# A change to a kernel

A Trainium2 kernel in raw Bass. Each change is traced through the code before it is run; then its result is given, and at the end why.

## The inputs

The reference program's inputs, by name, type and shape:

~~~text
x: float32 [16, 512, 128]
adj: float32 [512, 512]
L0_gnn_alpha_train: float32 [512]
L0_gnn_w: float32 [128, 128]
L0_gnn_d: float32 [128]
L0_gnn_fc_in_w: float32 [128, 128]
L0_gnn_fc_in_b: float32 [128]
L1_gnn_Wg0: float32 [128, 128]
L1_gnn_bg0: float32 [128]
L1_gnn_Wg1: float32 [128, 128]
L1_gnn_bg1: float32 [128]
L1_gnn_Wih: float32 [4, 512, 128]
L1_gnn_Whh: float32 [4, 512, 128]
L1_gnn_bih: float32 [4, 512]
L1_gnn_bhh: float32 [4, 512]
L2_gnn_W1: float32 [256, 128]
L2_gnn_b1: float32 [256]
L2_gnn_g1: float32 [256]
L2_gnn_be1: float32 [256]
L2_gnn_W2: float32 [128, 256]
L2_gnn_b2: float32 [128]
L2_gnn_g2: float32 [128]
L2_gnn_be2: float32 [128]
L3_gnn_W_lin: float32 [128, 128]
L3_gnn_W_val: float32 [128, 128]
L3_gnn_a: float32 [4, 32]
L3_gnn_W_out: float32 [128, 128]
L3_gnn_src: int32 [256]
L3_gnn_dst: int32 [256]
~~~

## The kernel

This version passes the check below. Parts that the changes do not touch are left out, as marked.

~~~python
import math
from contextlib import ExitStack
import concourse.bass as bass
from concourse import mybir
ALU = mybir.AluOpType
ACT = mybir.ActivationFunctionType
AX = mybir.AxisListType
F32 = mybir.dt.float32
F32R = mybir.dt.float32r
I32 = mybir.dt.int32
P = 128
EPS = 1e-5
N_STEPS = 8
DT = 1.0 / N_STEPS
BABY = 3
NCO = N_STEPS + 1
MAX_SKIP = 4
QB = 4
# ... lines 19 to 23 left out
def wait(eng, sem, value):
    if not isinstance(value, int) or value > 0:
        eng.wait_ge(sem, value)
def peeled(eng, n, step):
    step(0, n == 1)
    if n > 2:
        with eng.Fori(1, n - 1) as i:
            step(i, False)
    if n > 1:
        step(n - 1, True)
# ... lines 34 to 39 left out
def product(pe, out, lhs, rhs, start=True, stop=True):
    pe.matmul(out, lhs[0], rhs[0], start=start, stop=False)
    pe.matmul(out, lhs[0], rhs[1], start=False, stop=False)
    return pe.matmul(out, lhs[1], rhs[0], start=False, stop=stop)
def low_part(eng, out, full, high):
    return eng.tensor_tensor(out, full, high.bitcast(F32), ALU.subtract)
def allocators(nc, ctx):
    def sb(name, shape, dt=F32):
        return ctx.enter_context(nc.sbuf_tensor(name, shape, dt))
    def sem(name):
        return ctx.enter_context(nc.semaphore(name))
    return sb, sem
def phase_operators(nc, sh, d):
    C, D, N = sh.C, sh.D, sh.N
    with ExitStack() as ctx:
        sb, sem = allocators(nc, ctx)
# ... lines 56 to 66 left out
        L = sb("L", [P, C, N])
# ... lines 68 to 71 left out
        NI = NCO // BABY
        bsel = sb("bsel", [P, NCO, BABY])
        V = sb("V", [BABY, NI, D])
        U = sb("U", [P, C, BABY])
# ... lines 76 to 82 left out
        NE = sh.NE
        K = NE // P
# ... lines 85 to 103 left out
        ones = sb("ones", [P, P])
# ... lines 105 to 109 left out
        names = ("w_in", "fc_in", "a_in", "small_in", "x_in", "idn", "memsets", "pe_tile", "dve_tile",
                 "hi_done", "gate_done", "l_done", "lh_done", "ll_done", "own", "bsel_done", "eh_done", "e_done",
                 "u_done", "ss_done", "i_in", "iota_done", "perm_done", "g_done", "deg_done",
                 "dinv_done", "diag_done")
        S = {n: sem(n) for n in names}
# ... lines 115 to 117 left out
        at = {n: i for i, n in enumerate(order)}
        his = [n for n in order if n[:2] in ("LT", "L2", "L3", "B2", "T'")]
        def bank(name):
            return sh.psum[:, at[name] % 8, :]
# ... lines 122 to 197 left out
            def link(ins):
                chain[0] += 1
                ins.then_inc(S["own"], 1)
                dve.wait_ge(S["own"], chain[0])
# ... lines 202 to 224 left out
            def split(name):
                dve.wait_ge(S["hi_done"], his.index(name) + 1)
                r, j = node_power(name)
                low_part(dve, sh.LT[r][1][:, j, :], bank(name), sh.LT[r][0][:, j, :]).then_inc(S["dve_tile"], 1)
# ... lines 229 to 338 left out
            tile("S")
            dve.tensor_tensor(bt[:, 1, :], bank("S"), b01[:, 0, :], ALU.add).then_inc(S["dve_tile"], 1)
# ... lines 341 to 464 left out
def norm_scales(pool, sh, n, stats, work, mean, rstd, own, before, shift, free=None):
# ... lines 466 to 468 left out
    def link(k, ins):
        ins.then_inc(own, 1)
        pool.wait_ge(own, before + k)
# ... lines 472 to 489 left out
        self.sh = sh
# ... lines 491 to 494 left out
        self.scale = sb("nscale", [P, self.rows])
        self.shift = sb("nshift", [P, self.rows])
        self.own = sem("norm_own")
# ... lines 498 to 504 left out
    def scales(self, pool, g, own, before, free=None):
# ... lines 506 to 508 left out
        scale, shift = other or (self.scale, self.shift)
        C = self.sh.C
# ... lines 511 to 522 left out
        scale, shift = other or (self.scale, self.shift)
        C = self.sh.C
# ... lines 525 to 529 left out
def take_over(nc, sh, later):
    C, D, N, NB, J, NE = sh.C, sh.D, sh.N, sh.NB, sh.J, sh.NE
    bn = {}
    at = [-(-sh.region // 32) * 32]
    def room(name, shape, dt=F32, offset=None):
        t = nc.alloc_sbuf_tensor_at("z_" + name, shape, dt, offset=at[0] if offset is None else offset)
        if offset is None:
            at[0] += -(-4 * math.prod(shape[1:]) // 32) * 32
        return t
    row = J * N * 4
    first = later - (NB - QB) * row
    sh.ss = room("ss", [P, 2, NE])
    masks = at[0]
# ... lines 543 to 551 stand in the diff
    sh.free_from = at[0]
    bn["drow"] = room("drow", [P, N])
# ... lines 554 to 562 left out
    sh.free_to = first
    sh.hidden = room("hidden", [P, NB, J, N], offset=first)
# ... lines 565 to 568 left out
    sh.outputs_at = later + QB * row
    return bn
def phase_main(nc, sh, d):
    C, D, N, NB = sh.C, sh.D, sh.N, sh.NB
    NQ = NB // QB
    I, F, G, O = range(4)
# ... lines 575 to 581 stand in the diff
        XSl = sb("XSl", [P, 2, C, D], F32R)
        yh = sb("yh", [P, BABY, N], F32R)
        yl = sb("yl", [P, BABY, N], F32R)
        B2h = sb("B2h", [P, C, 2, D], F32R)
        B2l = sb("B2l", [P, C, 2, D], F32R)
        B1 = sb("B1", [P, C, 2, D])
        later = nc.sbuf_base
# ... lines 589 to 591 left out
        H1 = sb("Hodd", [P, QB, N])
        gates = sb("gates", [P, 4, N])
# ... lines 594 to 596 left out
        bi = sb("bi", [P, MAX_SKIP, 4])
        bh = sb("bh", [P, MAX_SKIP, 4])
        gbias = sb("gbias", [P, MAX_SKIP, 4])
# ... lines 600 to 603 left out
        J, K = sh.J, sh.NE // P
# ... lines 605 to 607 left out
        ych, ycl = yh, yl
# ... lines 609 to 611 left out
                    for t in (B2h, B2l))
# ... lines 613 to 619 stand in the diff
        rs = sh.rs
# ... lines 621 to 630 left out
        S = {n: sem("m_" + n) for n in names}
# ... lines 632 to 664 left out
        def taps(q, b):
            return [("xt", q, b)] + [("y", q, b, r, c) for r in (1, 2) for c in range(C)]
        def back(q, b):
            return [("b", q, b, c) for c in range(C)] + [("xb", q, b)]
        def giant(kind, q, a):
            return [(kind, q, a, j) for j in (0, 1)] + ([("th", q, a)] if kind == "t" else [])
# ... lines 671 to 678 left out
        def split(q, j):
            return [("xs", q, j)]
# ... lines 681 to 693 left out
            return [("a", n, c) for c in range(C)]
# ... lines 695 to 701 stand in the diff
            setup, merged = iter(adjacency()), []
            begin_ = parts.index(mix(NQ - 1, 2, 0))
# ... lines 704 to 709 left out
        def batch_norm():
            parts = [[("io",)]]
# ... lines 712 to 715 left out
        def flat(parts):
            return [item for part in parts for item in part]
# ... lines 718 to 725 stand in the diff
            rest = rest[rest.index(giant("t", 0, 1)) + 1:]
# ... lines 727 to 730 left out
            parts.append(list(late))
            return [item for item in flat(parts) if item is not None] + [("H", 0, 0)]
# ... lines 733 to 739 stand in the diff
        EVACUATED = ("xt", "b", "t", "s", "v", "r", "at", "wt", "w")
# ... lines 741 to 777 left out
        ring, high = {}, {}
        for item_ in order:
            kind_ = item_[0]
# ... lines 781 to 784 left out
            elif kind_ in ("y", "c") and item_[4] == C - 1:
                name_ = item_[:4]
# ... lines 787 to 793 stand in the diff
        def mixed(q, b, layer):
            return mixes.index(("c", q, b, layer)) % BABY
        def bank(n):
            return sh.psum[:, 4 + n % 4, :]
# ... lines 798 to 818 left out
            return slice(n, n + 2)
# ... lines 820 to 827 stand in the diff
            sp.dma_start(wih[:, :, :].rearrange("p k (g h) -> p k g h", g=4),
                         d["L1_gnn_Wih"].rearrange("k (g p) h -> p k g h", p=P)).then_inc(S["w_in"], 16)
# ... lines 830 to 886 left out
        def _(pe):
# ... lines 888 to 959 left out
            def conv_weigh(q, b, layer):
                n, m = ring["v", q, b, layer], mixed(q, b, layer)
                pe.wait_ge(S["ring_free"], ring["c", q, b, layer] + 1)
                if layer == 0 and q == 0 and b == 0:
                    pe.wait_ge(S["wg_done"], 1)
                begin(n)
# ... lines 966 to 975 stand in the diff
                pe.wait_ge(S["h_done"], HF * q + HF - 1 + b // 2)
                begin(n)
                for j in range(C):
                    cols = slice(j * P, (j + 1) * P)
# ... lines 980 to 1074 left out
        def _(act):
# ... lines 1076 to 1130 left out
            def lstm(q, k):
# ... lines 1132 to 1135 left out
                for gate in gates_of(t):
# ... lines 1137 to 1143 left out
                    act.activation(gates[:, gate, 0:n], sh.psum[:, gate, 0:n],
                                   ACT.Tanh if gate == G else ACT.Sigmoid,
                                   bias=gbias[:, p_ - 1, gate:gate + 1]).then_inc(gate_act[gate], 1)
# ... lines 1147 to 1151 left out
            def split_z(n):
# ... lines 1153 to 1159 left out
                act.activation(bn["XZh"][:, n % 2, :, :], sh.X[:, :, n, :], ACT.Copy).then_inc(S["xz_hi"], 1)
# ... lines 1161 to 1171 stand in the diff
                act.activation(bn["GHh"][:, b % 2, :], bank(ring["a", b]), ACT.Copy).then_inc(S["ring_hi"], 1)
            def widened_out(b, j):
                n = ring["w", b, j]
                act.wait_ge(S["ring_mm"], n + 1)
                if b == 0 and j == 0:
# ... lines 1177 to 1189 stand in the diff
                    taps_high(*at, 0)
# ... lines 1191 to 1194 left out
                elif kind == "th":
# ... lines 1196 to 1202 stand in the diff
                elif kind == "xz":
# ... lines 1204 to 1211 stand in the diff
                    widened_out(*at)
# ... lines 1213 to 1219 left out
        def _(dve):
# ... lines 1221 to 1240 left out
                dve.tensor_tensor(xb, bank(ring[name])[:, 0:D], xb, ALU.add).then_inc(S["ring_free"], 1)
            def giant(q, a, j):
                n = ring["t", q, a, j]
                dve.wait_ge(S["ring_mm"], n + 1)
                old = B1[:, chunks(j), :, :]
                dve.tensor_tensor(old, by_pair(bank(n)), old, ALU.add).then_inc(S["ring_free"], 1)
# ... lines 1247 to 1252 left out
                dve.tensor_tensor(xs, by_pair(bank(n)), xs, ALU.add).then_inc(S["ring_free"], 1)
            own = [0]
            def link(ins):
                own[0] += 1
                ins.then_inc(S["n_own"], 1)
                dve.wait_ge(S["n_own"], own[0])
# ... lines 1259 to 1274 left out
            def first_variances(q, a):
                n = QB * q + 2 * a
                wait(dve, S["x1_done"], n)
                variances(slice(C * n, C * (n + 2)), n1work).then_inc(S["var1_done"], 1)
            def first_shifts(q, a):
# ... lines 1280 to 1290 stand in the diff
                if layer == 0:
                    dve.tensor_tensor(us[b % 2], bank(n).rearrange("p (c d) -> p c d", c=C), RB0[:, :, :], ALU.add)\
                        .then_inc(S["ring_free"], 1)
                else:
                    hb = H[q % 2][:, b, :]
                    dve.tensor_tensor(hb, bank(n), RB1[:, :], ALU.add).then_inc(S["ring_free"], 1)
# ... lines 1297 to 1308 left out
            def second_stats(q, b):
                dve.wait_ge(S["ring_free"], ring["r", q, b] + 1)
                ins = norm.take_stats(dve, QB * q + b)
                if any(q == q_ and b + 1 == b1 for q_, _, b1 in norms):
                    link(ins)
# ... lines 1314 to 1327 left out
                    ins = dve.scalar_tensor_tensor(bn["own"][:, j, :], sh.ident[:, :], sh.dinv[:, j:j + 1],
                                                   bn["drow"][:, j * P:(j + 1) * P], ALU.mult, ALU.mult)
                ins.then_inc(S["own_done"], 1)
            def adjacency_scaled(j):
# ... lines 1332 to 1340 left out
                dve.tensor_tensor(diagonal, diagonal, bn["own"][:, j, :], ALU.add).then_inc(S["ah_done"], 1)
            def adjacency_low(j):
# ... lines 1343 to 1353 stand in the diff
                    .then_inc(S["ring_free"], 1)
            def widened_stats(b, j):
                dve.wait_ge(S["ring_hi"], high["w", b, j] + 1)
# ... lines 1357 to 1383 left out
            def hidden(q, k):
# ... lines 1385 to 1391 left out
                else:
                    done = HS * q + hs_before(k) + 1
                    dve.tensor_tensor(go, go, tcs[:, 0:n], ALU.mult).then_inc(S["c_own2"], 1)
                    dve.wait_ge(S["c_own2"], 2 * done - 1)
# ... lines 1396 to 1419 stand in the diff
                    taps_low(*at[:3])
# ... lines 1421 to 1429 left out
                    first_variances(*at)
# ... lines 1431 to 1437 stand in the diff
                    conv_relu(*at)
# ... lines 1439 to 1444 left out
                elif kind == "sh2":
# ... lines 1446 to 1459 stand in the diff
                    widened_stats(*at)
# ... lines 1461 to 1527 left out
def phase_batchnorm(nc, sh, d):
    C, D, N, NB = sh.C, sh.D, sh.N, sh.NB
    NP, NQ = NB // 2, NB // QB
# ... lines 1531 to 1550 stand in the diff
        def xb(b):
            return sh.X[:, :, bass.ds(b, 1), :].rearrange("p c o d -> p c (o d)")
# ... lines 1553 to 1555 left out
        def _(pe):
# ... lines 1557 to 1569 stand in the diff
                    n = QB * i + b
                    pe.wait_ge(S["z_done"], n + 1)
                    wait(pe, S["z_add"], n - QB + 1)
                    for c in range(C):
                        cols = slice(c * P, (c + 1) * P)
                        ins = pe.transpose(sh.psum[:, b, cols], tmp[:, b, cols], sh.ident[:, :])
                    ins.then_inc(S["z_mm"], 1)
            peeled(pe, NQ, second)
# ... lines 1578 to 1597 stand in the diff
                               bias=bsh[:, J:J + 1], scale=bsc[:, J:J + 1]).then_inc(S["z_done"], 1)
            def third(i, last):
                for b in range(QB):
                    if not last:
                        z(QB * (i + 1) + b, b)
                    if not isinstance(i, int) or i > 0:
                        if b == 0:
                            act.wait_ge(S["rstd_done"], i)
# ... lines 1606 to 1613 stand in the diff
            peeled(act, NQ, third)
        @block.vector
        def _(dve):
            chain = [0]
            def link(ins):
                chain[0] += 1
                ins.then_inc(S["own"], 1)
                dve.wait_ge(S["own"], chain[0])
            def batch_norm(js, k):
# ... lines 1623 to 1627 left out
                cols = slice(js[0], js[-1] + 1)
# ... lines 1629 to 1633 left out
            def second_stats(n):
                dve.wait_ge(S["o_out"], n + 1)
                dve.bn_stats(st2[:, 0, bass.ds(n, 1), :], O2[:, bass.ds(n, 1), :]).then_inc(S["ost_done"], 1)
# ... lines 1637 to 1650 stand in the diff
            def third(i, last):
# ... lines 1652 to 1657 left out
                if not isinstance(i, int) or i > 0:
                    dve.wait_ge(S["rstd_done"], i)
                    for b in range(QB):
                        ins = norm.apply_on_dve(dve, QB * (i - 1) + b, b, range(C - 1, C))
# ... lines 1662 to 1669 stand in the diff
            third_stats(NB - 1)
        @block.gpsimd
        def _(pool):
            def batch_norm(cols, k):
                pool.wait_ge(S["bmv_done"], k + 1)
                n = cols.stop - cols.start
                pool.tensor_tensor(bsc[:, cols], bmv[:, cols, 1], sh.const[:, sh.EPS, 0:n], ALU.add).then_inc(S["bve"], 1)
# ... lines 1677 to 1690 stand in the diff
                    wait(pool, S["x_done"], QB * g)
                    wait(pool, S["xd_done"], g)
                pool.wait_ge(S["stat_done"], QB * (g + 1))
# ... lines 1694 to 1696 left out
def phase_attention(nc, sh, d, out):
    C, D, N, NB = sh.C, sh.D, sh.N, sh.NB
    NE = d["L3_gnn_src"].shape[0]
    K = NE // P
    NH, DH = d["L3_gnn_a"].shape
    NQ, NP = NB // QB, NB // 2
    R = QB * NH
    with ExitStack() as ctx:
        sb, sem = allocators(nc, ctx)
        ss, lg = sh.ss, sh.lg
        GZ, GsT, WT = sh.GZ, sh.GsT, sh.aWT
# ... lines 1708 to 1711 left out
        acol = sb("acol", [P, 1])
# ... lines 1713 to 1721 stand in the diff
        s1 = sb("s1", [R, QB, NE])
        s2 = sb("s2", [R, QB, NE])
        inverse = sb("inverse", [P, NQ * K * R])
        aT = sb("aT", [P, K, NB, NH])
        va = sb("va", [P, QB, K, D])
        vah = sb("vah", [P, QB, K, D], F32R)
        val = sb("val", [P, QB, K, D], F32R)
# ... lines 1729 to 1737 stand in the diff
        block = ctx.enter_context(nc.Block())
# ... lines 1739 to 1801 left out
        def _(act):
            for s in (0, 1):
                act.activation(by_chunk(XH[:, s, :]), xb(s), ACT.Copy).then_inc(S["xh_done"], 1)
            def split_x(b, s):
                act.activation(by_chunk(XH[:, s, :]), xb(b), ACT.Copy).then_inc(S["xh_done"], 1)
            def gather(g, h, last):
# ... lines 1808 to 1824 stand in the diff
            def gather_quad(g, last):
# ... lines 1826 to 1833 left out
            peeled(act, NQ, gather_quad)
# ... lines 1835 to 1841 stand in the diff
                    act.wait_ge(S["va_done"], n + 1)
                    wait(act, S["y_mm"], n - QB + 1)
                    act.activation(vah[:, b, :, :], va[:, b, :, :], ACT.Copy).then_inc(S["va_hi"], 1)
# ... lines 1845 to 1859 left out
        def _(dve):
            chain = [0]
            def link(ins):
                chain[0] += 1
                ins.then_inc(S["own"], 1)
                dve.wait_ge(S["own"], chain[0])
# ... lines 1866 to 1884 left out
            def softmax_steps(part):
# ... lines 1886 to 1899 left out
                def spread_sums():
                    then(dve.tensor_tensor_scan(flat(sco)[:, ::-1], flat(pr)[:, ::-1], flat(s1)[:, ::-1], 0.0,
                                                ALU.add, ALU.max))
# ... lines 1903 to 1919 stand in the diff
# ... lines 1920 to 1934 left out
            dve.tensor_tensor(aT[:, :, :, :].rearrange("p k (q b) h -> p k q (b h)", q=NQ),
                              sh.psum[:, 5, 0:NQ * K * R].rearrange("p (k q r) -> p k q r", k=K, q=NQ),
                              inverse[:, :].rearrange("p (k q r) -> p k q r", k=K, q=NQ), ALU.mult)\
                .then_inc(S["at_done"], 1)
# ... lines 1939 to 1947 stand in the diff
            def out_stats(n):
                dve.wait_ge(S["o_add"], n + 1)
                norm.take_stats(dve, n).then_inc(S["stat_done"], 1)
            def attend(i, last):
                for b in range(QB):
# ... lines 1953 to 1966 stand in the diff
# ... lines 1967 to 1970 left out
        def _(pe):
            def gather_quad(g, last):
                for h in (0, 1):
                    n = QB * g + 2 * h
                    for s in (0, 1):
                        pe.wait_ge(S["xl_done"], n + s + 1)
                        for c in range(C):
                            cols = slice(c * D, (c + 1) * D)
                            for part in (XH, XL):
# ... lines 1980 to 1994 stand in the diff
                    if isinstance(g, int) and n == 0:
                        pe.wait_ge(S["wide_done"], 1)
# ... lines 1997 to 2002 left out
            for part, quads in enumerate(QUADS):
                for bk, rows, ready, count in ((5, s2, "ex_done", part + 1), (6, sco, "soft", 4 * (part + 1))):
                    pe.wait_ge(S[ready], count)
                    for k in range(K):
                        for q in range(quads.start, quads.stop):
                            at = (k * NQ + q) * R
                            ins = pe.transpose(sh.psum[:, bk, at:at + R], rows[:, q, k * P:(k + 1) * P],
# ... lines 2010 to 2027 stand in the diff
                                            start=(k == 0 and part is vah), stop=(k == K - 1 and part is val))
                    ins.then_inc(S["y_mm"], 1)
# ... lines 2030 to 2035 left out
    sh = Shared()
    sh.NB, sh.N, sh.D = d["x"].shape
    sh.C = sh.N // P
# ... lines 2039 to 2041 left out
        sb, sem = allocators(nc, ctx)
        sh.X = sb("X", [P, sh.C, sh.NB, sh.D])
        sh.ident = sb("ident", [P, P])
        sh.HALF, sh.PER_D, sh.QUARTER, sh.EPS, sh.ROOT, sh.MINUS, sh.ONE = range(7)
        sh.const_values = (0.5, 1.0 / sh.D, 0.25, EPS, -0.5, -1.0, 1.0)
        sh.const = sb("const", [P, len(sh.const_values), sh.C * QB])
        sh.psum = ctx.enter_context(nc.psum_tensor("psum", [P, 8, 512], F32))
        sh.norm = NormBuffers(sb, sem, sh)
        sh.A = sb("A", [P, sh.C, sh.N])
        sh.NE = d["L3_gnn_src"].shape[0]
        assert sh.NE % P == 0 and 2 * sh.NE == sh.N
        sh.R = QB * d["L3_gnn_a"].shape[0]
        sh.dinv = sb("dinv", [P, sh.C])
        sh.rs = sb("rs", [P, sh.C])
        sh.ioc = sb("ioc", [P, sh.C])
        sh.edges = nc.dram_tensor("edges", (1, 2 * sh.NE), F32, kind="Internal").ap()
        sh.degrees = nc.dram_tensor("degrees", (1, sh.N), F32, kind="Internal").ap()
        sh.sc = sb("sc", [P, sh.NE // P])
        sh.lg = sb("lg", [sh.R, sh.NE])
        sh.J = d["L2_gnn_W1"].shape[0] // P
        sh.region = nc.sbuf_base
# ... lines 2063 to 2091 left out
~~~

## The check

Each version is built for the chip and then run in the instruction-level simulator with its race detector on. The run must end, and the outputs must be finite and agree with the reference within bounds. A version can fail by a data race, a semaphore race, a deadlock, NaN or inf, wrong values, a read of memory that it has not written, or a refusal by the build. The simulator fills memory that was never written with NaN and refuses most reads of bytes that still belong to an earlier tile. The race detector takes semaphore waits and drains, with what follows from them, as order. Queue order serves between TensorE's matmuls and transposes, except in the row-tile case below; on another engine it does not order a compute instruction's write after an earlier compute instruction's read, whatever the distance. It also counts as data races, when nothing orders them, two engines on one PSUM bank and 32-partition quadrant, reads included; two matmuls from different row tiles of one tiling mode into one bank and quadrant; and two Pool instructions in which different Q7 cores both read or both write the same 16 partitions, the cores being counted from each operand's start partition. A wait on an engine's compute instruction covers its earlier compute instructions. Most reads of SBUF or PSUM bytes last written under another tensor's name are refused, padding included.

## Change 1, to the kernel above

~~~diff
--- before.py
+++ after.py
@@ -543,9 +543,10 @@
     sh.GZ = room("GZ", [P, C, 2, NE], F32R)
     weights = at[0]
     sh.GsT = room("GsT", [P, NE // P, N], F32R)
-    sh.aWT = (room("aWTh", [P, 3, P], F32R), room("aWTl", [P, 3, P], F32R))
+    sh.aWT = room("aWT", [P, 3, P])
     sh.kept = at[0]
-    sh.WT = (room("WTh", [P, 2 * J, P], F32R), room("WTl", [P, 2 * J, P], F32R))
+    sh.WT = (room("WTh", [P, J, P], F32R), room("WTl", [P, J, P], F32R))
+    sh.W2T = room("W2T", [P, J, P])
     sh.par1 = room("par1", [P, 3, J])
     sh.par2 = room("par2", [P, 3, 1])
     sh.st1 = room("st1", [P, J, NB, 6])
@@ -575,7 +576,9 @@
     with ExitStack() as ctx:
         sb, sem = allocators(nc, ctx)
         AT = (sb("ATh", [P, C, N], F32R), sb("ATl", [P, C, N], F32R))
-        Wgs = [(sb(f"Wg{i}h", [P, D], F32R), sb(f"Wg{i}l", [P, D], F32R)) for i in (0, 1)]
+        Wg0 = sb("Wg0", [P, D])
+        Wg1h = sb("Wg1h", [P, D], F32R)
+        Wg1l = sb("Wg1l", [P, D], F32R)
         RB0 = sb("RB0", [P, C, D])
         RB1 = sb("RB1", [P, N])
         XSh = sb("XSh", [P, 2, C, D], F32R)
@@ -613,7 +616,7 @@
         H = (sh.A, H1)
         wih = H1
         whh = gates
-        Wg = [gates[:, 3, i * D:(i + 1) * D] for i in (0, 1)]
+        Wg1 = gates[:, 3, 0:D]
         bg0 = gates[:, 3, 2 * D:3 * D]
         ones = gates[:, 3, 3 * D:4 * D]
         diag = cell[:, 0, :].rearrange("p (c d) -> p c d", c=C)
@@ -695,7 +698,7 @@
         def widened(n):
             return [("w", n, j) for j in range(J)]
         def adjacency():
-            return [[("xz", 0), ("own",), ("at", 0)], [("at", 1), ("ah", 0)], [("ah", 1), ("al", 0), ("at", 2)],
+            return [[("xz", 0), ("dia",), ("at", 0)], [("at", 1), ("ah", 0)], [("ah", 1), ("al", 0), ("at", 2)],
                     [("al", 1), ("at", 3), ("ah", 2)], [("ah", 3), ("wt", 0), ("al", 2)], [("al", 3), ("wt", 1)],
                     [("xz", 1)]]
         def with_adjacency(parts):
@@ -718,8 +721,9 @@
         def prologue():
             sets = [("set", n) for n in range(NSET)]
             late = iter(sets[C + 1:])
-            parts = [split(0, 0), split(0, 1), taps(0, 0)[:1], sets[0:C + 1], taps(0, 0)[1:], split(0, 2), taps(0, 1),
-                     split(0, 3), back(0, 0), taps(0, 2), back(0, 1), [next(late)], giant("t", 0, 0), taps(0, 3),
+            parts = [split(0, 0), split(0, 1), taps(0, 0)[:1], sets[0:C], taps(0, 0)[1:], split(0, 2), taps(0, 1),
+                     split(0, 3), back(0, 0), [("own", 0)], taps(0, 2), [("own", 1)], back(0, 1), sets[C:C + 1],
+                     [next(late)], giant("t", 0, 0), taps(0, 3),
                      giant("s", 0, 0), first_norm(0, 0), back(0, 2), applied(0, 0), [next(late)]]
             parts += [split(0, 4), applied(0, 1), split(0, 5), back(0, 3), [next(late)], giant("t", 0, 1)]
             rest = stages(0)
@@ -733,7 +737,7 @@
         WORK = {"xt": 43, "y": 68, "b": 156, "t": 272, "s": 272, "c": 68, "r": 43, "at": 43, "wt": 43, "a": 68, "w": 68}
         def work_of(item):
             if item[0] == "v":
-                return 132 if item[3] == 0 else 68
+                return 88 if item[3] == 0 else 68
             return WORK.get(item[0], 0)
         FILL = {(1, True): 450, (2, True): 700, (2, False): 360, (3, True): 660, (3, False): 430, (4, True): 520,
                 (4, False): 350}
@@ -787,7 +791,7 @@
             else:
                 continue
             ring[name_] = len(ring)
-            if kind_ in ("xt", "y", "b", "c", "wt", "a", "w"):
+            if kind_ in ("xt", "y", "b", "a", "w") or name_ == ("wt", 0) or kind_ == "c" and item_[3] == 1:
                 high[name_] = len(high)
         norms = [item_[1:] for item_ in order if item_[0] == "ln2"]
         mixes = [name for name in ring if name[0] == "c"]
@@ -820,8 +824,8 @@
         block = ctx.enter_context(nc.Block())
         @block.sync
         def _(sp):
-            for i in (0, 1):
-                sp.dma_start(Wg[i], d[f"L1_gnn_Wg{i}"]).then_inc(S["g_in"], 16)
+            sp.dma_start(Wg0[:, :], d["L1_gnn_Wg0"]).then_inc(S["g_in"], 16)
+            sp.dma_start(Wg1, d["L1_gnn_Wg1"]).then_inc(S["g_in"], 16)
             sp.dma_start(bg0, d["L1_gnn_bg0"].rearrange("(o h) -> o h", o=1).broadcast_to([P, D]))\
                 .then_inc(S["g_in"], 16)
             sp.dma_start(bg1[:, :], d["L1_gnn_bg1"].rearrange("(h o) -> h o", o=1)).then_inc(S["g_in"], 16)
@@ -966,10 +970,9 @@
                 if layer == 0:
                     for j in range(C):
                         cols = slice(j * P, (j + 1) * P)
-                        ins = product(pe, bank(n)[:, cols], (ych[:, m, cols], ycl[:, m, cols]),
-                                      (Wgs[0][0][:, :], Wgs[0][1][:, :]))
+                        ins = pe.matmul(bank(n)[:, cols], ych[:, m, cols].bitcast(F32), Wg0[:, :], start=True, stop=True)
                 else:
-                    ins = product(pe, bank(n), (Wgs[1][0][:, :], Wgs[1][1][:, :]), (ych[:, m, :], ycl[:, m, :]))
+                    ins = product(pe, bank(n), (Wg1h[:, :], Wg1l[:, :]), (ych[:, m, :], ycl[:, m, :]))
                 ins.then_inc(S["ring_mm"], 1)
             def residual(q, b):
                 n = ring["r", q, b]
@@ -1161,11 +1164,10 @@
             def adjacency_high(j):
                 act.wait_ge(S["ah_done"], j + 1)
                 act.activation(bn["AhTh"][:, j, :], bn["turned" + "hl"[j % 2]][:, :], ACT.Copy).then_inc(S["ah_hi"], 1)
-            def weights_high(i):
-                act.wait_ge(S["ring_mm"], ring["wt", i] + 1)
-                k = 3 if i else 2 * J
-                act.activation((sh.aWT if i else sh.WT)[0][:, :, :],
-                               bank(ring["wt", i])[:, 0:k * P].rearrange("p (k h) -> p k h", h=P), ACT.Copy)\
+            def weights_high():
+                n = ring["wt", 0]
+                act.wait_ge(S["ring_mm"], n + 1)
+                act.activation(sh.WT[0][:, :, :], bank(n)[:, 0:J * P].rearrange("p (k h) -> p k h", h=P), ACT.Copy)\
                     .then_inc(S["ring_hi"], 1)
             def aggregate_high(b):
                 act.wait_ge(S["ring_mm"], ring["a", b] + 1)
@@ -1177,13 +1179,15 @@
                     act.wait_ge(S["p_in"], 96)
                 act.activation(sh.hidden[:, b, j, :], bank(n), ACT.Identity, bias=sh.par1[:, 0, j:j + 1])\
                     .then_inc(S["ring_hi"], 1)
-            act.wait_ge(S["g_in"], 64)
-            for i in (0, 1):
-                act.activation(Wgs[i][0][:, :], Wg[i], ACT.Copy).then_inc(S["wg_hi"], 1)
+            def conv_weights():
+                act.wait_ge(S["g_in"], 64)
+                act.activation(Wg1h[:, :], Wg1, ACT.Copy).then_inc(S["wg_hi"], 1)
             for item in order:
                 kind, at = item[0], item[1:]
                 if kind == "set":
                     set_up(*at)
+                elif item == ("own", 1):
+                    conv_weights()
                 elif kind == "xs":
                     split_x(*at)
                 elif kind == "xt":
@@ -1196,7 +1200,7 @@
                     giant_high(*at)
                 elif kind == "ap1":
                     apply_first(*at)
-                elif kind == "c" and at[-1] == C - 1:
+                elif kind == "c" and at[-1] == C - 1 and at[2] == 1:
                     conv_high(*at[:3])
                 elif kind == "relu":
                     conv_relu(*at)
@@ -1204,8 +1208,8 @@
                     split_z(*at)
                 elif kind == "ah":
                     adjacency_high(*at)
-                elif kind == "wt":
-                    weights_high(*at)
+                elif item == ("wt", 0):
+                    weights_high()
                 elif kind == "a" and at[-1] == C - 1:
                     aggregate_high(at[0])
                 elif kind == "w":
@@ -1280,11 +1284,15 @@
                 dve.wait_ge(S["root1_done"], 2 * q + a + 1)
                 dve.scalar_tensor_tensor(n1shift[:, :], n1work[:, 0, :], -0.5, n1scale[:, :], ALU.mult, ALU.mult)\
                     .then_inc(S["ln1_done"], 1)
-            def conv_low(q, b, layer):
-                name = ("c", q, b, layer)
-                dve.wait_ge(S["ring_hi"], high[name] + 1)
-                m = mixed(q, b, layer)
-                low_part(dve, ycl[:, m, :], bank(ring[name]), ych[:, m, :]).then_inc(S["ring_free"], 1)
+            def conv_mixed(q, b, layer):
+                name, m = ("c", q, b, layer), mixed(q, b, layer)
+                n = ring[name]
+                if layer == 0:
+                    dve.wait_ge(S["ring_mm"], n + 1)
+                    dve.tensor_copy(ych[:, m, :].bitcast(F32), bank(n)).then_inc(S["ring_free"], 1)
+                else:
+                    dve.wait_ge(S["ring_hi"], high[name] + 1)
+                    low_part(dve, ycl[:, m, :], bank(n), ych[:, m, :]).then_inc(S["ring_free"], 1)
             def conv_out(q, b, layer):
                 n = ring["v", q, b, layer]
                 dve.wait_ge(S["ring_mm"], n + 1)
@@ -1343,11 +1351,16 @@
                 dve.wait_ge(S["ah_hi"], j + 1)
                 low_part(dve, bn["AhTl"][:, j, :], bn["turned" + "hl"[j % 2]][:, :], bn["AhTh"][:, j, :])\
                     .then_inc(S["ah_lo"], 1)
-            def weights_low(i):
-                dve.wait_ge(S["ring_hi"], high["wt", i] + 1)
-                to, k = (sh.aWT, 3) if i else (sh.WT, 2 * J)
-                low_part(dve, to[1][:, :, :], bank(ring["wt", i])[:, 0:k * P].rearrange("p (k h) -> p k h", h=P),
-                         to[0][:, :, :]).then_inc(S["ring_free"], 1)
+            def weights_out(i):
+                n = ring["wt", i]
+                tiles = bank(n).rearrange("p (k h) -> p k h", h=P)
+                if i == 0:
+                    dve.wait_ge(S["ring_hi"], high["wt", 0] + 1)
+                    low_part(dve, sh.WT[1][:, :, :], tiles[:, 0:J, :], sh.WT[0][:, :, :])
+                    dve.tensor_copy(sh.W2T[:, :, :], tiles[:, J:2 * J, :]).then_inc(S["ring_free"], 1)
+                else:
+                    dve.wait_ge(S["ring_mm"], n + 1)
+                    dve.tensor_copy(sh.aWT[:, :, :], tiles[:, 0:3, :]).then_inc(S["ring_free"], 1)
             def aggregate_low(b):
                 dve.wait_ge(S["ring_hi"], high["a", b] + 1)
                 low_part(dve, bn["GHl"][:, b % 2, :], bank(ring["a", b]), bn["GHh"][:, b % 2, :])\
@@ -1396,24 +1409,28 @@
                     dve.tensor_copy(hh[:, s % 2, 0:n], go).then_inc(S["c_own2"], 1)
                     dve.wait_ge(S["c_own2"], 2 * done)
                     low_part(dve, hl[:, s % 2, 0:n], go, hh[:, s % 2, 0:n]).then_inc(S["hs_done"], 1)
-            dve.wait_ge(S["g_in"], 64)
-            dve.memset(ones, 1.0)
-            for c in range(C):
-                ins = dve.tensor_scalar(diag[:, c, :], sh.ident[:, :], rs[:, c:c + 1], None, ALU.mult)
-            ins.then_inc(S["ones_done"], 1)
-            for c in range(C):
-                ins = dve.tensor_scalar(RB0[:, c, :], bg0, rs[:, c:c + 1], None, ALU.mult)
-            link(ins)
-            for i in (0, 1):
-                dve.wait_ge(S["wg_hi"], i + 1)
-                ins = low_part(dve, Wgs[i][1][:, :], Wg[i], Wgs[i][0][:, :])
-            ins.then_inc(S["wg_done"], 1)
-            dve.wait_ge(S["b_in"], 32)
-            dve.tensor_tensor(gbias[:, :, :], bi[:, :, :], bh[:, :, :], ALU.add).then_inc(S["gbias_done"], 1)
+            def row_sum_diagonal():
+                dve.memset(ones, 1.0)
+                for c in range(C):
+                    ins = dve.tensor_scalar(diag[:, c, :], sh.ident[:, :], rs[:, c:c + 1], None, ALU.mult)
+                ins.then_inc(S["ones_done"], 1)
+            def conv_constants():
+                dve.wait_ge(S["g_in"], 64)
+                for c in range(C):
+                    ins = dve.tensor_scalar(RB0[:, c, :], bg0, rs[:, c:c + 1], None, ALU.mult)
+                link(ins)
+                dve.wait_ge(S["wg_hi"], 1)
+                low_part(dve, Wg1l[:, :], Wg1, Wg1h[:, :]).then_inc(S["wg_done"], 1)
+                dve.wait_ge(S["b_in"], 32)
+                dve.tensor_tensor(gbias[:, :, :], bi[:, :, :], bh[:, :, :], ALU.add).then_inc(S["gbias_done"], 1)
             for item in order:
                 kind, at = item[0], item[1:]
                 if kind == "set":
                     set_up(*at)
+                elif item == ("own", 0):
+                    row_sum_diagonal()
+                elif item == ("own", 1):
+                    conv_constants()
                 elif kind == "xt":
                     taps_low(*at, 0)
                 elif kind == "y" and at[-1] == C - 1:
@@ -1431,7 +1448,7 @@
                 elif kind == "sh1":
                     first_shifts(*at)
                 elif kind == "c" and at[-1] == C - 1:
-                    conv_low(*at[:3])
+                    conv_mixed(*at[:3])
                 elif kind == "v":
                     conv_out(*at)
                 elif kind == "relu":
@@ -1446,14 +1463,14 @@
                     second_shifts(*at)
                 elif kind == "ap2":
                     apply_second(*at)
-                elif kind == "own":
+                elif kind == "dia":
                     own_diagonal()
                 elif kind == "at":
                     adjacency_scaled(*at)
                 elif kind == "al":
                     adjacency_low(*at)
                 elif kind == "wt":
-                    weights_low(*at)
+                    weights_out(*at)
                 elif kind == "a" and at[-1] == C - 1:
                     aggregate_low(at[0])
                 elif kind == "w":
@@ -1531,20 +1548,18 @@
     J = d["L2_gnn_W1"].shape[0] // P
     with ExitStack() as ctx:
         sb, sem = allocators(nc, ctx)
-        H1, WT = sh.hidden, sh.WT
+        H1 = sh.hidden
         par1, par2, st1 = sh.par1, sh.par2, sh.st1
-        HI = nc.alloc_sbuf_tensor_at("HI", [P, 2 * QB, N], F32R, offset=sh.free_from)
-        LO = nc.alloc_sbuf_tensor_at("LO", [P, 2 * QB, N], F32R, offset=sh.free_from + 2 * QB * N * 4)
-        assert sh.free_from + 4 * QB * N * 4 <= sh.free_to
+        U = nc.alloc_sbuf_tensor_at("U", [P, J * QB, N], F32, offset=sh.free_from)
+        assert sh.free_from + J * QB * N * 4 <= sh.free_to
         O2 = nc.alloc_sbuf_tensor_at("O2", [P, NB, N], F32, offset=sh.outputs_at)
-        parts = tuple([t[:, k, :] for k in range(2 * QB)] for t in (HI, LO))
         tmp = sh.A
         st2 = sb("st2", [P, 1, NB, 6])
         bmv = sb("bmv", [P, J + 1, 2])
         bsc = sb("bsc", [P, J + 1])
         bsh = sb("bsh", [P, J + 1])
         norm = sh.norm
-        names = ("own", "bmv_done", "bve", "brstd", "bn_done", "u_done", "t_hi", "t_lo", "t_lo1", "o_mm", "o_out",
+        names = ("own", "bmv_done", "bve", "brstd", "bn_done", "u_done", "o_mm", "o_out",
                  "ost_done", "z_done", "z_mm", "z_add", "stat_done", "norm_own", "rstd_done", "x_done", "xd_done")
         S = {n: sem("b_" + n) for n in names}
         block = ctx.enter_context(nc.Block())
@@ -1557,13 +1572,11 @@
             def second(i, last):
                 for b in range(QB):
                     n = QB * i + b
-                    pe.wait_ge(S["t_lo"], n + 1)
-                    pe.wait_ge(S["t_lo1"], n + 1)
                     wait(pe, S["o_out"], n - QB + 1)
                     for j in range(J):
-                        ins = product(pe, sh.psum[:, 4 + b, :], (WT[0][:, J + j, :], WT[1][:, J + j, :]),
-                                      (parts[0][J * b + j], parts[1][J * b + j]), start=(j == 0),
-                                      stop=(j == J - 1))
+                        pe.wait_ge(S["u_done"], J * n + j + 1)
+                        ins = pe.matmul(sh.psum[:, 4 + b, :], sh.W2T[:, j, :], U[:, J * b + j, :], start=(j == 0),
+                                        stop=(j == J - 1))
                     ins.then_inc(S["o_mm"], 1)
             def third(i, last):
                 for b in range(QB):
@@ -1578,20 +1591,13 @@
             peeled(pe, NQ, third)
         @block.scalar
         def _(act):
-            def second_out(n, b):
-                act.wait_ge(S["o_mm"], n + 1)
-                act.activation(O2[:, bass.ds(n, 1), :], sh.psum[:, 4 + b, :], ACT.Identity,
-                               bias=par2[:, 0, 0:1]).then_inc(S["o_out"], 1)
             def second(i, last):
                 for b in range(QB):
                     n = QB * i + b
-                    wait(act, S["t_lo"], n - 1)
-                    wait(act, S["t_lo1"], n - 1)
+                    wait(act, S["o_mm"], n - QB + 1)
                     for j in range(J):
-                        act.activation(tmp[:, J * (b % 2) + j, :], H1[:, bass.ds(n, 1), j, :].rearrange("p o n -> p (o n)"), ACT.Relu,
-                                       bias=bsh[:, j:j + 1], scale=bsc[:, j:j + 1]).then_inc(S["u_done"], 1)
-                    if not isinstance(i, int) or n >= 2:
-                        second_out(n - 2, (b - 2) % QB)
+                        act.activation(U[:, J * b + j, :], H1[:, bass.ds(n, 1), j, :].rearrange("p o n -> p (o n)"),
+                                       ACT.Relu, bias=bsh[:, j:j + 1], scale=bsc[:, j:j + 1]).then_inc(S["u_done"], 1)
             def z(n, b):
                 wait(act, S["z_mm"], n - QB + 1)
                 act.activation(tmp[:, b, :], O2[:, bass.ds(n, 1), :], ACT.Identity,
@@ -1606,8 +1612,6 @@
                         norm.apply(act, QB * (i - 1) + b, b, range(C - 1)).then_inc(S["x_done"], 1)
             act.wait_ge(S["bn_done"], 1)
             peeled(act, NQ, second)
-            for n in (NB - 2, NB - 1):
-                second_out(n, n % QB)
             act.wait_ge(S["bn_done"], 2)
             for b in range(QB):
                 z(b, b)
@@ -1637,14 +1641,11 @@
             def second(i, last):
                 for b in range(QB):
                     n = QB * i + b
-                    wait(dve, S["o_mm"], n - QB + 1)
-                    for j in range(J):
-                        dve.wait_ge(S["u_done"], J * n + j + 1)
-                        dve.tensor_copy(parts[0][J * b + j], tmp[:, J * (b % 2) + j, :]).then_inc(S["t_hi"], 1)
-                    dve.wait_ge(S["t_hi"], J * n + 1)
-                    low_part(dve, parts[1][J * b], tmp[:, J * (b % 2), :], parts[0][J * b]).then_inc(S["t_lo"], 1)
-                    if not isinstance(i, int) or n >= 3:
-                        second_stats(n - 3)
+                    dve.wait_ge(S["o_mm"], n + 1)
+                    dve.tensor_scalar(O2[:, bass.ds(n, 1), :], sh.psum[:, 4 + b, :], par2[:, 0, 0:1], None, ALU.add)\
+                        .then_inc(S["o_out"], 1)
+                    if not isinstance(i, int) or n >= 1:
+                        second_stats(n - 1)
             def third_stats(n):
                 dve.wait_ge(S["z_add"], n + 1)
                 norm.take_stats(dve, n).then_inc(S["stat_done"], 1)
@@ -1662,8 +1663,7 @@
                     ins.then_inc(S["xd_done"], 1)
             batch_norm(list(range(J)), 0)
             peeled(dve, NQ, second)
-            for n in range(NB - 3, NB):
-                second_stats(n)
+            second_stats(NB - 1)
             dve.wait_ge(S["ost_done"], NB)
             batch_norm([J], 1)
             peeled(dve, NQ, third)
@@ -1677,14 +1677,6 @@
                 pool.wait_ge(S["bve"], k + 1)
                 pool.tensor_tensor(bsc[:, cols], bsc[:, cols], sh.const[:, sh.ROOT, 0:n], ALU.pow).then_inc(S["brstd"], 1)
             batch_norm(slice(0, J), 0)
-            def second(i, last):
-                for b in range(QB):
-                    n = QB * i + b
-                    for j in range(1, J):
-                        pool.wait_ge(S["t_hi"], J * n + j + 1)
-                        ins = low_part(pool, parts[1][J * b + j], tmp[:, J * (b % 2) + j, :], parts[0][J * b + j])
-                    ins.then_inc(S["t_lo1"], 1)
-            peeled(pool, NQ, second)
             batch_norm(slice(J, J + 1), 1)
             def quad_norm(g, last):
                 def free():
@@ -1713,9 +1705,7 @@
         wide = sb("wide", [P, 2 * R - NH])
         XH = sb("aXH", [P, 2, N], F32R)
         XL = sb("aXL", [P, 2, N], F32R)
-        ZH = sb("ZH", [P, QB, N], F32R)
-        ZL = sb("ZL", [P, QB, N], F32R)
-        uq = sb("uq", [P, 2, NE])
+        Z = sb("Z", [P, QB, N])
         lr = sb("lr", [P, 2, NE])
         V = sb("aV", [P, NB, K, D])
         sco = sb("sco", [R, QB, NE])
@@ -1729,9 +1719,9 @@
         last_mean = sb("last_mean", [P, QB * C])
         last_norm = (sb("last_scale", [P, QB * C]), sb("last_shift", [P, QB * C]))
         norm = sh.norm
-        names = ("w_in", "own", "wide0", "wide_done", "xh_done", "xl_done", "z_mm", "z_hi", "z_lo", "uv_mm", "uv_out",
+        names = ("w_in", "own", "wide0", "wide_done", "xh_done", "xl_done", "z_mm", "z_out", "uv_mm", "v_out",
                  "lr_done", "sc_mm", "sc_done", "sd_done", "ex_done", "soft", "at_mm", "at_done", "va_done",
-                 "va_hi", "va_lo", "y_mm", "y_hi", "y_lo", "o_mm", "o_add", "stat_done", "norm_own",
+                 "va_hi", "va_lo", "y_mm", "y_out", "o_mm", "o_add", "stat_done", "norm_own",
                  "rstd_done", "x_done", "xd_done", "stored")
         S = {n: sem("a_" + n) for n in names}
         QUADS = (slice(0, NQ - 1), slice(NQ - 1, NQ))
@@ -1808,17 +1798,15 @@
                 for s in (0, 1):
                     n = QB * g + 2 * h + s
                     act.wait_ge(S["z_mm"], n + 1)
-                    act.activation(ZH[:, s, :], sh.psum[:, s, :], ACT.Copy).then_inc(S["z_hi"], 1)
+                    act.activation(Z[:, s, :], sh.psum[:, s, :], ACT.Copy).then_inc(S["z_out"], 1)
                     if not last:
                         split_x(n + 2, s)
                 for s in (0, 1):
                     n = QB * g + 2 * h + s
                     act.wait_ge(S["uv_mm"], n + 1)
-                    wait(act, S["lr_done"], QB * g + 2 * h)
-                    act.activation(uq[:, s, :], sh.psum[:, 2 + s, 0:NE], ACT.Copy).then_inc(S["uv_out"], 1)
                     act.activation(V[:, bass.ds(n, 1), :, :],
                                    sh.psum[:, 2 + s, NE:2 * NE].rearrange("p (k d) -> p k d", k=K), ACT.Copy)\
-                        .then_inc(S["uv_out"], 1)
+                        .then_inc(S["v_out"], 1)
             def exponentials(part):
                 act.wait_ge(S["sd_done"], part + 1)
                 act.activation(s2[:, QUADS[part], :], s1[:, QUADS[part], :], ACT.Exp).then_inc(S["ex_done"], 1)
@@ -1835,7 +1823,7 @@
             exponentials(1)
             def scattered_high(n, b):
                 act.wait_ge(S["y_mm"], n + 1)
-                act.activation(ZH[:, b, :], sh.psum[:, b, :], ACT.Copy).then_inc(S["y_hi"], 1)
+                act.activation(Z[:, b, :], sh.psum[:, b, :], ACT.Copy).then_inc(S["y_out"], 1)
             def attend(i, last):
                 for b in range(QB):
                     n = QB * i + b
@@ -1903,17 +1891,14 @@
                 return maximum, spread_maximum, differences, sums, spread_sums
             early = softmax_steps(0)
             def gather(g, h, last):
-                for s in (0, 1):
-                    n = QB * g + 2 * h + s
-                    dve.wait_ge(S["z_hi"], n + 1)
-                    low_part(dve, ZL[:, s, :], sh.psum[:, s, :], ZH[:, s, :]).then_inc(S["z_lo"], 1)
                 if last:
                     for step in early[0:2] if h == 0 else early[3:4]:
                         step()
                 for s in (0, 1):
                     n = QB * g + 2 * h + s
-                    dve.wait_ge(S["uv_out"], 2 * n + 1)
-                    dve.scalar_tensor_tensor(lr[:, s, :], uq[:, s, :], 0.2, uq[:, s, :], ALU.mult, ALU.max)\
+                    dve.wait_ge(S["uv_mm"], n + 1)
+                    u = sh.psum[:, 2 + s, 0:NE]
+                    dve.scalar_tensor_tensor(lr[:, s, :], u, 0.2, u, ALU.mult, ALU.max)\
                         .then_inc(S["lr_done"], 1)
                 if last:
                     early[2 if h == 0 else 4]()
@@ -1939,9 +1924,6 @@
             def weighted_low(n, b):
                 dve.wait_ge(S["va_hi"], n + 1)
                 low_part(dve, val[:, b, :, :], va[:, b, :, :], vah[:, b, :, :]).then_inc(S["va_lo"], 1)
-            def scattered_low(n, b):
-                dve.wait_ge(S["y_hi"], n + 1)
-                low_part(dve, ZL[:, b, :], sh.psum[:, b, :], ZH[:, b, :]).then_inc(S["y_lo"], 1)
             def residual(n, b):
                 dve.wait_ge(S["o_mm"], n + 1)
                 dve.tensor_tensor(xb(n), by_chunk(sh.psum[:, 4 + b, :]), xb(n), ALU.add).then_inc(S["o_add"], 1)
@@ -1953,14 +1935,10 @@
                     n = QB * i + b
                     first = isinstance(i, int) and i == 0
                     weighted_low(n, b)
-                    if not first or b >= 2:
-                        scattered_low(n - 2, (b - 2) % QB)
                     if not first or b >= 3:
                         residual(n - 3, (b - 3) % QB)
                         out_stats(n - 3)
             peeled(dve, NQ, attend)
-            for n in (NB - 2, NB - 1):
-                scattered_low(n, n % QB)
             for n in range(NB - 3, NB):
                 residual(n, n % QB)
                 out_stats(n)
@@ -1980,15 +1958,14 @@
                                 ins = pe.matmul(sh.psum[:, s, :], part[:, s, cols], GZ[:, c, :, :],
                                                 start=(c == 0 and part is XH), stop=(c == C - 1 and part is XL))
                         ins.then_inc(S["z_mm"], 1)
-                    wait(pe, S["uv_out"], 2 * n)
+                    wait(pe, S["v_out"], n)
+                    wait(pe, S["lr_done"], n)
                     for s in (0, 1):
-                        pe.wait_ge(S["z_lo"], n + s + 1)
-                        product(pe, sh.psum[:, 2 + s, 0:NE], (WT[0][:, 0, :], WT[1][:, 0, :]),
-                                (ZH[:, s, 0:NE], ZL[:, s, 0:NE]))
+                        pe.wait_ge(S["z_out"], n + s + 1)
+                        pe.matmul(sh.psum[:, 2 + s, 0:NE], WT[:, 0, :], Z[:, s, 0:NE], start=True, stop=True)
                         for k in range(K):
                             cols = slice(NE + k * P, NE + (k + 1) * P)
-                            ins = product(pe, sh.psum[:, 2 + s, cols], (ZH[:, s, cols], ZL[:, s, cols]),
-                                          (WT[0][:, 1, :], WT[1][:, 1, :]))
+                            ins = pe.matmul(sh.psum[:, 2 + s, cols], Z[:, s, cols], WT[:, 1, :], start=True, stop=True)
                         ins.then_inc(S["uv_mm"], 1)
                     if h == 0:
                         wait(pe, S["sc_done"], g)
@@ -2010,18 +1987,17 @@
                                                sh.ident[0:R, 0:R])
             ins.then_inc(S["at_mm"], 1)
             def project(n, b):
-                pe.wait_ge(S["y_lo"], n + 1)
+                pe.wait_ge(S["y_out"], n + 1)
                 wait(pe, S["o_add"], n - 1)
                 for c in range(C):
                     cols = slice(c * P, (c + 1) * P)
-                    ins = product(pe, sh.psum[:, 4 + b, cols], (ZH[:, b, cols], ZL[:, b, cols]),
-                                  (WT[0][:, 2, :], WT[1][:, 2, :]))
+                    ins = pe.matmul(sh.psum[:, 4 + b, cols], Z[:, b, cols], WT[:, 2, :], start=True, stop=True)
                 ins.then_inc(S["o_mm"], 1)
             def attend(i, last):
                 for b in range(QB):
                     n = QB * i + b
                     pe.wait_ge(S["va_lo"], n + 1)
-                    wait(pe, S["y_lo"], n - QB + 1)
+                    wait(pe, S["y_out"], n - QB + 1)
                     for k in range(K):
                         for part in (vah, val):
                             ins = pe.matmul(sh.psum[:, b, :], part[:, b, k, :], GsT[:, k, :],
~~~

### Trace

1. The diff, hunk by hunk:
   - `take_over`: `aWT` becomes one F32 tile, `WT` shrinks to J tiles per half, and `W2T` (F32) is new. Offsets after `GsT` fall.
   - `phase_main` buffers: `Wg0` F32, with `Wg1h`/`Wg1l`. `Wg1` is in `gates[:, 3, 0:D]`.
   - Item order: the old `("own",)` becomes `("dia",)`. `("own", 0)` and `("own", 1)` enter the prologue, and set C moves after them.
   - Work table: 88 for layer 0 "v". `high` drops layer 0 "c" and `("wt", 1)`.
   - SP: loads of `Wg0` and `Wg1` on `g_in`.
   - PE `conv_weigh`: layer 0 is one fp32 matmul per `j`.
   - ACT: `weights_high`, `conv_weights` and the dispatch.
   - DVE: `conv_mixed`, `weights_out`, `row_sum_diagonal`, `conv_constants` and the dispatch.
   - `phase_batchnorm`: `HI`/`LO` become `U`. `t_hi`, `t_lo`, `t_lo1` and Pool's `second` go. `O2` is written by DVE.
   - `phase_attention`: `ZH`/`ZL` become `Z`, and `uq` goes. `uv_out` becomes `v_out`, `z_hi`/`z_lo` become `z_out`, and `y_hi`/`y_lo` become `y_out`. DVE reads u from PSUM banks 2 and 3.

2. Space. With N=512, J=2 and P=128, `aWT` falls from 3072 to 1536 bytes, and the W1/W2 tiles from 4096 to 3072. `U` takes J*QB*N*4 = 16384 bytes where `HI` and `LO` took 32768. Nothing grows. What lies under `sh.region` is partly left out, so no overlap is claimed from it.

3. Are the prologue constants ready? `g_in` receives 16 each for `Wg0`, `Wg1`, `bg0` and `bg1`, so 64 is the full count. ACT waits 64 and writes `Wg1h`, giving `wg_hi` = 1. DVE waits 64, then `dve.wait_ge(S["wg_hi"], 1)`, and signals `wg_done`. PE's first `conv_weigh` has `pe.wait_ge(S["wg_done"], 1)`, which follows DVE's wait on the DMA of `Wg0`. That closes the read of `Wg0`. `ones` and `diag` need only `ident` and `rs`, so they need no `g_in`. Set C comes after both "own" items. The body of `set_up` is left out.

4. `conv_mixed`, layer 0. DVE waits `ring_mm` ≥ n+1 and copies the bank to `ych[:, m, :]`, then increments `ring_free`. PE waits `ring_free` ≥ ring[c]+1 before reading. Could PE still be reading that slot from three mixes before? The wait on mix n covers every earlier PE instruction, so an earlier "v" issued before this "c" is done. The exact interleaving is left out. `high` counts only the layer 1 mixes, and ACT runs `conv_high` only for `at[2] == 1`, so `ring_hi` agrees with it.

5. `weights_out`. For i=0, ACT reads the bank first and increments `ring_hi`; DVE waits for that, reads the bank twice, and increments `ring_free` on the second instruction. For i=1, only DVE reads, after `ring_mm`. `high` has `("wt", 0)` only, which matches the single `weights_high` call. No two engines meet on the bank.

6. Batchnorm `second`.
   - At n=0, ACT writes `U` slots 0 and 1, with `u_done` 1 and 2. PE waits `J * n + j + 1` = 1, then 2, and accumulates in bank 4. DVE waits `o_mm` ≥ 1, writes `O2`, and gives `o_out` = 1.
   - At n=4, ACT waits `o_mm` ≥ 1, so `U` slots 0 and 1 are free; PE waits `o_out` ≥ 1, so bank 4 is free.
   - `second_stats(n - 1)` covers 0 to NB-2 and the tail NB-1. `ost_done` reaches NB.
   - ACT's `z` reads `O2` after `bn_done` ≥ 2, which follows those statistics. Pool's removed loop leaves no waiter on `t_lo1`. This closes.

7. Attention, Z path. ACT writes `Z[:, s, :]` after `z_mm` ≥ n+1, and that PE instruction follows the preceding half's uv matmuls, so the overwrite is ordered. PE waits `z_out` ≥ n+s+1 before reading, so bank s is also drained before its next write. Closed.

8. Attention, uv banks. PE before the second half (n=2) waits `v_out` ≥ 2 and `lr_done` ≥ 2: one increment per image each, so both readers of banks 2 and 3 have finished with images 0 and 1. PE against the readers closes.

9. Are those two readers ordered with each other? For g=0, h=0, s=0, n=0:
   - ACT: `act.wait_ge(S["uv_mm"], n + 1)`, then reads `sh.psum[:, 2 + s, NE:2 * NE]`, bank 2, columns 256 to 511, on 128 partitions.
   - DVE: `dve.wait_ge(S["uv_mm"], n + 1)`, then reads `u = sh.psum[:, 2 + s, 0:NE]`, bank 2, columns 0 to 255, on 128 partitions.

   Both are released by the same increment. ACT's former `wait(act, S["lr_done"], ...)` is removed, and DVE's wait on `uv_out`, which put it behind ACT, is replaced. DVE has no wait on `v_out`, and ACT has none on `lr_done` here. The later PE wait joins both only after they have read. So nothing orders the two accesses to one bank in the same four quadrants. The Trainium skill's PSUM page says that ScalarE reading beside VectorE raises `PSUM_COLLISION` even at disjoint columns, and the check counts reads. The same holds for s=1 on bank 3, and for every later half.

10. The same DVE instruction passes `u` as both tensor inputs: `scalar_tensor_tensor(lr[:, s, :], u, 0.2, u, ALU.mult, ALU.max)`. The PSUM page allows VectorE only one tensor input from PSUM, and says a second is read as zeros with no error. On the chip this would give max(0.2u, 0), which is wrong for both signs. Whether the build refuses it is not shown; the page's "no error" speaks against relying on a refusal.

11. Attend. ACT copies bank b to `Z[:, b, :]` after `y_mm`; PE `project` waits `y_out` ≥ n+1, and y at n waits `y_out` ≥ n-3, so bank b is drained before reuse. `scattered_low` goes together with every `y_lo` wait. DVE's `residual` uses banks 4 to 7 after `o_mm`. No further conflict appears.

12. Ranking. The unordered reads of banks 2 and 3 by ACT and DVE follow from the printed waits on every schedule and would be reported in the first attention gather. The double PSUM input is a second fault: it would be met earlier only if the build refuses it, and otherwise shows as wrong values. The forecast is a data race on a PSUM bank, with a build refusal as the alternative.

Verdict before the run: it fails with a data race (chance of passing: 4 in 100).

### Result

The version was refused by the build.

~~~text
AssertionError: scalar_tensor_tensor: in0 and in1 cannot both be in PSUM; an instruction reads at most one non-scalar input from PSUM (copy one to SBUF first)
  line 1914, in _: peeled(dve, NQ, gather_quad)
  line 28, in peeled: step(0, n == 1)
  line 1912, in gather_quad: gather(g, h, last)
  line 1901, in gather: dve.scalar_tensor_tensor(lr[:, s, :], u, 0.2, u, ALU.mult, ALU.max)\
~~~

## Trying a fix

Step 10 found this: the refused in0 and in1 at line 1901 are its two `u` inputs. DVE must first put u in SBUF; `lr` can hold it, with a wait between. Step 9's collision also needs curing: DVE must wait for `v_out`, as the copy still reads ACT's bank.

~~~diff
--- before.py
+++ after.py
@@ -1720,5 +1720,5 @@
         last_norm = (sb("last_scale", [P, QB * C]), sb("last_shift", [P, QB * C]))
         norm = sh.norm
-        names = ("w_in", "own", "wide0", "wide_done", "xh_done", "xl_done", "z_mm", "z_out", "uv_mm", "v_out",
+        names = ("w_in", "own", "wide0", "wide_done", "xh_done", "xl_done", "z_mm", "z_out", "uv_mm", "v_out", "u_out",
                  "lr_done", "sc_mm", "sc_done", "sd_done", "ex_done", "soft", "at_mm", "at_done", "va_done",
                  "va_hi", "va_lo", "y_mm", "y_out", "o_mm", "o_add", "stat_done", "norm_own",
@@ -1897,7 +1897,8 @@
                 for s in (0, 1):
                     n = QB * g + 2 * h + s
-                    dve.wait_ge(S["uv_mm"], n + 1)
-                    u = sh.psum[:, 2 + s, 0:NE]
-                    dve.scalar_tensor_tensor(lr[:, s, :], u, 0.2, u, ALU.mult, ALU.max)\
+                    dve.wait_ge(S["v_out"], n + 1)
+                    dve.tensor_copy(lr[:, s, :], sh.psum[:, 2 + s, 0:NE]).then_inc(S["u_out"], 1)
+                    dve.wait_ge(S["u_out"], n + 1)
+                    dve.scalar_tensor_tensor(lr[:, s, :], lr[:, s, :], 0.2, lr[:, s, :], ALU.mult, ALU.max)\
                         .then_inc(S["lr_done"], 1)
                 if last:
~~~

The copy has one PSUM input and the later instruction none. `v_out` puts DVE behind ACT on banks 2 and 3, and `u_out` counts one per image, so n + 1 fits. PE's existing wait on `lr_done` covers both DVE instructions. Overwriting `lr` is ordered if the left-out score matmuls precede the next half's uv matmuls, which is likely. No buffer is added; the main risk is a fault elsewhere that the refusal hid. Chance of passing: 82 in 100.

The patched version was refused by the build.

~~~text
DOES NOT COMPILE: [INTERNAL_ERROR] [NCC_INLA001] Unhandled exception with message: === BIR verification failed ===
Reason: Instruction output is consumed by FP32r matmult I-848 but is not rounded to FP32r
Instruction: I-8183
Opcode: TensorCopy
Instruction Source: (TensorCopy: I-8183)Source Kernel "kernel:"File "kernel.py",line 1292
Output index: 0
Argument AP:
Access Pattern: [[1536,128],[1,512]]
Offset: 0
Memory Location: {yh}@SB<0,152128>(128x6144)#Internal DebugInfo: <yh||[128, 3, 512]>
[cut]
~~~

### A second try, on top of the first

The run shows the first fault gone; one it hid now shows, and no attention line is named. The message, cut at the end, says that TensorCopy I-8183, line 1292, writes `yh` unrounded while FP32r matmult I-848 consumes `yh`. `ych` is `yh`, and the change's `conv_mixed` copies layer 0 into `ych[:, m, :].bitcast(F32)`. Layer 1's `product` reads the same tensor as F32R, so rounding is required of this TensorCopy. An F32R copy would round layer 0's values, which now have no low part. The repair must give the fp32 mix an F32 tensor. `ycf`, at the offset of `yh`, keeps the slots and the space; `later` stays put. `Z`, `U`, `aWT` and `W2T` are already F32 tensors.

~~~diff
--- before.py
+++ after.py
@@ -585,4 +585,5 @@
         XSl = sb("XSl", [P, 2, C, D], F32R)
         yh = sb("yh", [P, BABY, N], F32R)
+        ycf = nc.alloc_sbuf_tensor_at("ycf", [P, BABY, N], F32, offset=nc.sbuf_base - 4 * BABY * N)
         yl = sb("yl", [P, BABY, N], F32R)
         B2h = sb("B2h", [P, C, 2, D], F32R)
@@ -971,5 +972,5 @@
                     for j in range(C):
                         cols = slice(j * P, (j + 1) * P)
-                        ins = pe.matmul(bank(n)[:, cols], ych[:, m, cols].bitcast(F32), Wg0[:, :], start=True, stop=True)
+                        ins = pe.matmul(bank(n)[:, cols], ycf[:, m, cols], Wg0[:, :], start=True, stop=True)
                 else:
                     ins = product(pe, bank(n), (Wg1h[:, :], Wg1l[:, :]), (ych[:, m, :], ycl[:, m, :]))
@@ -1290,5 +1291,5 @@
                 if layer == 0:
                     dve.wait_ge(S["ring_mm"], n + 1)
-                    dve.tensor_copy(ych[:, m, :].bitcast(F32), bank(n)).then_inc(S["ring_free"], 1)
+                    dve.tensor_copy(ycf[:, m, :], bank(n)).then_inc(S["ring_free"], 1)
                 else:
                     dve.wait_ge(S["ring_hi"], high[name] + 1)
~~~

Layer 0 writes and reads only `ycf`; layer 1 and the taps write `yh` before reading it, so each read should meet its own tensor's bytes. The offset is 152128 if `sbuf_base` ends just after `yh`, whose row is 6144 bytes. `take_over` already lays tensors over others. No semaphore count changes. Left-out waits on slot reuse and a further fault behind the cut message remain the risks. Chance of passing: 77 in 100.

The patched version passed the check.

The run confirms both patches together, on no chip; the first was also built alone, where the assertion was gone, and the second never was. The first cures the PSUM fault and puts DVE behind ACT on each of banks 2 and 3; u passes through SBUF again, as before the change. The second only quiets the verifier: `ycf` keeps bytes and values. "DVE must first put u in SBUF" is too strong: ACT could copy it, as into `uq`. Nor "must" DVE wait for `v_out`: ACT could wait for DVE. Nor "must" the repair give the fp32 mix an F32 tensor: layer 0 could go back to its high and low parts. The `lr` order rested on left-out lines.

## Why change 1 failed

The deciding rule counts tensor inputs by memory, not by bytes: a VectorE instruction may take one from PSUM, and the same view passed twice counts as two. The builder asserts it, and the Trainium skill's PSUM page gives the same limit for the engine. Before the change, `uq` protected these lines: ACT filled this SBUF tile and handed it over through `uv_out`, so this DVE instruction had no PSUM input.

The second fault breaks a rule that the verifier applies to a named tensor: a TensorCopy's output that an FP32r matmult consumes has to be written rounded to FP32r. A bitcast on the output makes the write plain F32 and leaves it in the same tensor. Before the change, layer 0 was multiplied through `product` with a high and a low part, like layer 1, and `conv_mixed` with its bitcast did not exist.

On a chip. The build refuses this version, so no program exists and nothing reaches a chip.

On a chip. The build refuses this version, so no program exists and nothing reaches a chip.

The trace in hindsight. Step 10 found the first cause and quoted the line, but step 12 ranked it below the race. Step 10 took the page's "no error", which is said of the chips, as a sign that the builder would not refuse. The check as printed names "a refusal by the build" among the ways in which a version fails, and every version is built before it is simulated. Step 12's order, race first, needed the illegal instruction to be accepted.

Step 4 missed the second refusal: it followed the waits around `ych` and not the dtype in which the tensor is written.

Step 9's race stands in the printed code, since ACT and DVE are released by the same increment and read one bank. No run shows it: both failing versions stopped at the build, and the first patch had already put DVE behind `v_out`. The byte totals of step 2 and the semaphore counts of step 8 recount correctly.

To carry over. When a change lets VectorE read PSUM, as by dropping an SBUF copy, count the instruction's tensor inputs that now lie there, the same view passed twice counting as two. When it writes an F32R tensor without rounding, as through a bitcast, look for FP32r matmuls that read that tensor. Both breaches are met at the build, so rank them before any race.
